# A change to a kernel

A Trainium2 kernel in raw Bass. Each change is traced through the code before it is run; then its result is given, and at the end why.

## The inputs

From the reference program:

~~~python
kernel_name = 'mk_macaron_d1_jaxref_r8_3975e0'
_drawn_inputs = setup_inputs
def setup_inputs(seed: int=0):
    np.random.seed(seed)
    _w = jnp.asarray
    def _L0_attn_setup():
        import jax, jax.numpy as jnp
        import numpy as np
        HEADS = 16
        KV_HEADS = 4
        DIM_HEAD = 128
        DIM = 256
        ROPE_BASE = 10000.0
        def rotate_half(t):
            t1, t2 = jnp.split(t, 2, axis=-1)
            return jnp.concatenate((-t2, t1), axis=-1)
        def apply_rotary(t, cos, sin):
            return t * cos + rotate_half(t) * sin
        key = jax.random.key(seed)
        ks = jax.random.split(key, 6)
        b, n = (4, 128)
        s = 1.0 / np.sqrt(DIM)
        x = jax.random.normal(ks[0], (b, n, DIM), dtype=jnp.float32)
        Wq = jax.random.normal(ks[1], (DIM, HEADS * DIM_HEAD), dtype=jnp.float32) * s
        Wk = jax.random.normal(ks[2], (DIM, KV_HEADS * DIM_HEAD), dtype=jnp.float32) * s
        Wv = jax.random.normal(ks[3], (DIM, KV_HEADS * DIM_HEAD), dtype=jnp.float32) * s
        Wo = jax.random.normal(ks[4], (HEADS * DIM_HEAD, DIM), dtype=jnp.float32) * s
        head_scale = 1.0 + 0.02 * jax.random.normal(ks[5], (1, HEADS, 1, 1), dtype=jnp.float32)
        return {'x': x, 'Wq': Wq, 'Wk': Wk, 'Wv': Wv, 'Wo': Wo, 'head_scale': head_scale}
    _L0_attn_in = _L0_attn_setup()
    def _L0_ffn_setup():
        import jax, jax.numpy as jnp
        import numpy as np
        D_MODEL = 256
        D_EXPERT = 1024
        EPS = 1e-08
        def ternary_quant(w):
            scale = jnp.mean(jnp.abs(w)) + EPS
            q = jnp.clip(jnp.round(w / scale), -1.0, 1.0) * scale
            return w + jax.lax.stop_gradient(q - w)
        key = jax.random.key(seed)
        k_x, k_up, k_gate, k_down = jax.random.split(key, 4)
        std_in = 1.0 / np.sqrt(D_MODEL)
        std_exp = 1.0 / np.sqrt(D_EXPERT)
        return {'x': jax.random.normal(k_x, (4, 256, D_MODEL), dtype=jnp.float32), 'W_up': jax.random.normal(k_up, (D_EXPERT, D_MODEL), dtype=jnp.float32) * std_in, 'W_gate': jax.random.normal(k_gate, (D_EXPERT, D_MODEL), dtype=jnp.float32) * std_in, 'W_down': jax.random.normal(k_down, (D_MODEL, D_EXPERT), dtype=jnp.float32) * std_exp}
    _L0_ffn_in = _L0_ffn_setup()
    _d = {'L0_attn_x': _L0_attn_in['x'], 'L0_attn_Wq': _L0_attn_in['Wq'], 'L0_attn_Wk': _L0_attn_in['Wk'], 'L0_attn_Wv': _L0_attn_in['Wv'], 'L0_attn_Wo': _L0_attn_in['Wo'], 'L0_attn_head_scale': _L0_attn_in['head_scale'], 'L0_ffn_W_up': _L0_ffn_in['W_up'], 'L0_ffn_W_gate': _L0_ffn_in['W_gate'], 'L0_ffn_W_down': _L0_ffn_in['W_down']}
    _x0 = _d['L0_attn_x']
    _d['L0_attn_x'] = jax.random.normal(jax.random.fold_in(jax.random.key(seed), 1), (16, 256, 256), dtype=_x0.dtype)
    del _x0
    return _d
def setup_inputs(seed=0):
    import zlib
    import numpy as np
    out = dict(_drawn_inputs(seed))
    spreads = {}
    factors = {}
    for name, (base, spread) in spreads.items():
        noise = np.random.default_rng([zlib.crc32(name.encode()), seed]).standard_normal(out[name].shape)
        drawn = base * np.exp(spread * noise) if base else spread * noise
        out[name] = jnp.asarray(drawn.astype(out[name].dtype))
    for name, factor in factors.items():
        out[name] = (out[name] * factor).astype(out[name].dtype)
    return out
~~~

## The kernel

This version passes the check below. Parts that the changes do not touch are left out, as marked.

~~~python
from contextlib import ExitStack
import numpy as np
import concourse.bass as bass
from concourse import mybir
F32 = mybir.dt.float32
F16 = mybir.dt.float16
BF16 = mybir.dt.bfloat16
ALU = mybir.AluOpType
ACT = mybir.ActivationFunctionType
AX = mybir.AxisListType
BATCH, SEQ, D = 16, 256, 256
HEADS, KV, DH = 16, 4, 128
E = 1024
TOK = BATCH * SEQ
P = 128
DC = D // P
FC = E // P
TILE = 512
TILES = TOK // TILE
SUB = TILE // P
PAIRS = HEADS // 2
STEPS = BATCH * PAIRS
# ... lines 23 to 26 left out
VS = 2.0 ** -8
PS = 2.0 ** 12
HSC = 2.0 ** -5
MASKED = -1e36
def program(nc, x, wq, wk, wv, wo, hscale, wu, wg, wd, cos_t, sin_t, out):
    ctx = ExitStack()
    with ctx:
# ... lines 34 to 37 left out
        def sem(name):
            return ctx.enter_context(nc.semaphore(name))
        X = sb("X", [P, TOK // P * D], F32)
        XH = sb("XH", [P, DC, TOK], F16)
        XL = sb("XL", [P, DC, TOK], F16)
        TU = sb("TU", [P, DC, E], F16)
        TG = sb("TG", [P, DC, E], F16)
        TD = sb("TD", [P, FC, D], F16)
        WQH, WQL = (sb(n, [P, DC, HEADS * DH], F16) for n in ("WQH", "WQL"))
        WKH, WKL = (sb(n, [P, DC, KV * DH], F16) for n in ("WKH", "WKL"))
        WVH, WVL = (sb(n, [P, DC, KV * DH], F16) for n in ("WVH", "WVL"))
        WOH, WOL = (sb(n, [P, HEADS, D], F16) for n in ("WOH", "WOL"))
        ARENA = sb("ARENA", [P, 8192], F32)
        RQ, RO = ARENA[:, 0:4096], ARENA[:, 4096:8192]
        OH = ARENA[:, 0:2048].bitcast(F16)
        OL = ARENA[:, 2048:4096].bitcast(F16)
        XN7 = ARENA[:, 4096:5120].rearrange("p (b n) -> p b n", b=4)
        IDF = sb("IDF", [P, P], F32)
        MASK = sb("MASK", [P, 2 * P], F32)
        SCR = sb("SCR", [P, 9216], F32)
        RU, RG, RD = X[:, 4096:6144], X[:, 6144:8192], SCR[:, 4096:6144]
        RK, RV = SCR[:, 7168:8192], SCR[:, 8192:9216]
        def pieces(lo, hi, dt, b):
            a = SCR[:, lo:hi]
            return (a.bitcast(dt) if dt is not F32 else a).rearrange("p (b n) -> p b n", b=b)
        SG, H32 = pieces(0, 1024, F32, 2), pieces(1024, 2048, F32, 2)
        HH, HL = pieces(2048, 3072, F16, 4), pieces(3072, 4096, F16, 4)
        XN = pieces(6144, 7168, F32, 4)
# ... lines 66 to 75 stand in the diff
        ST = sb("ST", [P, 4, 6], F32)
        MV = sb("MV", [P, 4, 2], F32)
        VE = sb("VE", [P, 4], F32)
        RSTD = sb("RSTD", [P, 4], F32)
        NEGHALF = sb("NEGHALF", [P, 4], F32)
        WARM = sb("WARM", [P, 2], F32)
        HS = sb("HS", [P, HEADS], F32)
        PSUMS = sb("PSUMS", [P, 4], F32)
        FTOT = sb("FTOT", [P, 4], F32)
# ... lines 85 to 102 left out
        NM = sb("NM", [P, 2, 4], F32)
        RS = sb("RS", [P, 2, 4], F32)
        RI = sb("RI", [P, 2, 4], F32)
        bank = [pb(f"bank{i}") for i in range(8)]
        UB, GB, YB, TB = bank[0:2], bank[2:4], bank[4:6], bank[6:8]
        PJ, SBK, OB, WB = bank[0:2], bank[2:4], bank[4], bank[5]
        xin = [sem(f"x_in{i}") for i in range(4)]
        ffn_raw = [sem(f"ffn_raw{i}") for i in range(3)]
        attn_raw, hs_in, tab_in = sem("attn_raw"), sem("hs_in"), sem("tab_in")
        consts = sem("consts_ready")
        neghalf = sem("neghalf_ready")
        f_part = [sem(f"f_partial{i}") for i in range(3)]
        tern = [sem(f"ternary_ready{i}") for i in range(3)]
        f_tot, f_sc, tern_a, less = (sem(n) for n in ("f_total", "f_scales", "tern_first_cmp", "tern_cmp"))
        a_sc_dve = sem("a_scale_steps")
        hs_mul, a_part, a_tot, a_sc = sem("wo_head_scaled"), sem("a_partial"), sem("a_total"), sem("a_scales")
        w_hi, w_ready = sem("w_hi"), sem("attn_weights_ready")
        ln_st, ln_mv, ln_ve, ln_rs, ln_xn, ln_t, ln_xh, ln_xl = (
            sem("ln_" + n) for n in ("stats", "meanvar", "vareps", "rstd", "xn", "turned", "xh", "xl"))
        ff = [{n: sem(f"{n}_{l}") for n in ("u_done", "g_done", "silu_done", "h_done", "hh_done", "hl_done",
                                            "down_done", "y_done", "x_done")} for l in range(2)]
        half_done, out_done = sem("last_sums_half_done"), sem("out_done")
        proj, swap, mul, add, qk_hi, qk_lo, v_hi, v_lo = (
# ... lines 126 to 133 stand in the diff
        ov = out.rearrange("b (t p) d -> p (b t) d", p=P)
        XV = X[:, :].rearrange("p (j d) -> p j d", d=D)
        def wait(eng, s, value):
            if not isinstance(value, int) or value > 0:
                eng.wait_ge(s, value)
        def wait_alone(eng, s, value):
            if not isinstance(value, int):
                value = eng.to_reg(value)
                eng.wait_ge(consts, 5)
# ... lines 143 to 145 left out
        CUTS = [(RQ, WQH, WQL, 1024, 0), (RK, WKH, WKL, 256, 1), (RV, WVH, WVL, 256, 2), (RO, WOH, WOL, 1024, 3)]
# ... lines 147 to 152 left out
        def quarter(i, q):
            raw, t = ((RU, TU), (RG, TG), (RD, TD))[i]
            if i < 2:
                cut = lambda a: a[:, :, q * 256:(q + 1) * 256]
                return cut(raw.rearrange("p (c e) -> p c e", c=DC)), cut(t)
            return raw[:, q * 512:(q + 1) * 512], flat(t)[:, q * 512:(q + 1) * 512]
        def real(b, i, lag):
            return not isinstance(b, int) or 0 <= PAIRS * b + i - lag < STEPS
        def ln_jobs(n):
            if isinstance(n, int) and n == 0:
                return [(-1, 3, 5, 1, 1)]
            if isinstance(n, int) and n == TILES - 1:
                return [(4, 5, 6, 2 * n, n - 1)]
            return [(0, 1, 2, 2 * n, n + 1), (4, 5, 6, 2 * n + 1, n - 1)]
        def ends(b):
            return None if isinstance(b, int) and not 0 <= b - 2 < BATCH else b - 2
        def batches(eng, body):
            body(0)
            body(1)
# ... lines 172 to 179 stand in the diff
                body(n)
        block = ctx.enter_context(nc.Block())
        @block.sync
        def _(sp):
            sp.dma_start(XV[:, 0:4, :], xv[:, 0:4, :]).then_inc(xin[0], 16)
            sp.dma_start(RU, wu.rearrange("(c p) e -> p c e", p=P)).then_inc(ffn_raw[0], 16)
            sp.dma_start(RG, wg.rearrange("(c p) e -> p c e", p=P)).then_inc(ffn_raw[1], 16)
            sp.dma_start(RD, wd.rearrange("(c p) d -> p c d", p=P)).then_inc(ffn_raw[2], 16)
            sp.dma_start(XV[:, 4:8, :], xv[:, 4:8, :]).then_inc(xin[1], 16)
            sp.dma_start(XV[:, 8:12, :], xv[:, 8:12, :]).then_inc(xin[2], 16)
            sp.dma_start(RK, wk.rearrange("(c p) e -> p c e", p=P)).then_inc(attn_raw, 16)
            sp.dma_start(RV, wv.rearrange("(c p) e -> p c e", p=P)).then_inc(attn_raw, 16)
            sp.dma_start(RQ, wq.rearrange("(c p) e -> p c e", p=P)).then_inc(attn_raw, 16)
            sp.dma_start(RO, wo.rearrange("(h p) d -> p h d", p=P)).then_inc(attn_raw, 16)
# ... lines 194 to 199 stand in the diff
            for half in range(2):
                j = TOK // P - SUB + 2 * half
                sp.wait_ge(ff[1]["x_done"], j + 2)
                sp.dma_start(ov[:, j:j + 2, :], XV[:, j:j + 2, :]).then_inc(out_done, 16)
            sp.wait_ge(out_done, 16 * (TILES + 1))
        @block.gpsimd
        def _(gp):
            gp.memset(NEGHALF[:, :], -0.5).then_inc(neghalf, 1)
            gp.memset(PMAX[:, :], 0.0).then_inc(consts, 1)
            gp.memset(IDF[:, :], 0.0).then_inc(consts, 1)
            gp.memset(MASK[:, :], 0.0).then_inc(consts, 1)
            gp.wait_ge(consts, 3)
            gp.affine_select(out=IDF[:, :], in_=IDF[:, :], compare_op=ALU.not_equal, fill=1.0, base=0,
                             pattern=[[-1, P]], channel_multiplier=1).then_inc(consts, 1)
            gp.affine_select(out=MASK[:, P:2 * P], in_=MASK[:, P:2 * P], compare_op=ALU.is_ge, fill=MASKED, base=0,
                             pattern=[[-1, P]], channel_multiplier=1).then_inc(consts, 1)
            def rstd(q):
                wait(gp, ln_xn, 4 * q)
                wait_alone(gp, ln_mv, 4 * q + 4)
                gp.tensor_scalar(VE[:, :], MV[:, :, 1], 1.0 / LNS ** 2, EPS / LNS ** 2, ALU.mult, ALU.add).then_inc(ln_ve, 1)
                gp.wait_ge(ln_ve, q + 1)
                gp.tensor_tensor(RSTD[:, :], VE[:, :], NEGHALF[:, :], ALU.pow).then_inc(ln_rs, 1)
            def compare(f):
                for i, q in LESS[f]:
                    gp.wait_ge(f_sc, (1, 4, 6)[i])
                    raw, t = quarter(i, q)
                    gp.tensor_scalar(t, raw, FNEG[:, i:i + 1], None, ALU.is_lt).then_inc(less, 1)
            def ffn(layer, n, jobs):
                s = ff[layer]
                for f in range(FC):
                    gp.wait_ge(s["hh_done"], FC * n + f + 1)
                    gp.tensor_tensor(HL[:, f % 4, :], H32[:, f % 2, :], HH[:, f % 4, :], ALU.subtract).then_inc(s["hl_done"], 1)
# ... lines 232 to 236 left out
                    if layer == 0 and isinstance(n, int) and (n, f) == (2, 6):
                        gp.wait_ge(a_part, 11)
                        gp.partition_all_reduce(AMAX[:, :], PM4[:, :], P, bass.bass_isa.ReduceOp.max).then_inc(a_tot, 1)
                    if layer == 1 and isinstance(n, int) and n == 0 and f == 0:
                        rows_rstd(BATCH - 1)
            def rope_add(r, m):
                wait(gp, qk_lo, r - 1)
                gp.wait_ge(mul, r + 1)
                gp.tensor_tensor(QK[:, m, :], M1[:, m, :], M2[:, m, :], ALU.add).then_inc(add, 1)
            def rope_lo(r, m, hi, lo):
                gp.wait_ge(qk_hi, r + 1)
                gp.tensor_tensor(lo, QK[:, m, :], hi, ALU.subtract).then_inc(qk_lo, 1)
            def rows_rstd(e):
                wait_alone(gp, a_mv, 2 * e + 2)
                gp.tensor_scalar(VE[:, 0:2], MV[:, 0:2, 1], 1.0 / LNS ** 2, EPS / LNS ** 2, ALU.mult, ALU.add).then_inc(a_ve, 1)
                gp.wait_ge(a_ve, e + 1)
                gp.tensor_tensor(RSTD[:, 0:2], VE[:, 0:2], NEGHALF[:, 0:2], ALU.pow).then_inc(a_rs, 1)
            def norm(e, par):
# ... lines 255 to 263 stand in the diff
                    u, t = 2 * b + g, PAIRS * b + i
                    r, m = 5 * u + 1 + k, (5 * g + 1 + k) % 2
                    if real(b, i, 0):
                        if k == 0:
                            if isinstance(b, int) and b + i == 0:
                                gp.wait_ge(ff[0]["down_done"], FC * TILES - 2)
                            rope_add(r - 1, 1 - m)
                        if isinstance(b, int) and b + i == 0:
                            gp.wait_ge(ff[0]["down_done"], FC * TILES)
                        rope_add(r, m)
                    if real(b, i, 2):
                        norm(t - 2, i % 2)
                    if real(b, i, 0):
# ... lines 277 to 279 left out
                    if i == 0 and ends(b) is not None:
                        rows_rstd(ends(b))
                    if isinstance(b, int) and (b, i) == (0, 0):
                        rstd(2 * TILES - 1)
            gp.wait_ge(neghalf, 1)
            rstd(0)
            for i in range(3):
                if i == 2:
                    compare(-1)
                gp.wait_ge(f_part[i], 1)
                gp.partition_all_reduce(FTOT[:, i:i + 1], PSUMS[:, i:i + 1], P, bass.bass_isa.ReduceOp.add).then_inc(f_tot, 1)
# ... lines 291 to 299 left out
        def _(act):
# ... lines 301 to 303 left out
            def ln_hi(q, tile, banks=TB):
                for c in range(DC):
                    act.wait_ge(ln_t, 2 * q + c + 1)
                    act.copy(XH[:, c, bass.ds(tile * TILE, TILE)], banks[c][:, :]).then_inc(ln_xh, 1)
            def ffn(layer, n, jobs):
                s = ff[layer]
                for f in range(FC):
                    j = FC * n + f
                    act.wait_ge(s["u_done"], j + 1)
                    wait(act, s["h_done"], j - 1)
                    act.activation(SG[:, f % 2, :], UB[f % 2][:, :], ACT.Silu, scale=SU16[:, 0:1]).then_inc(s["silu_done"], 1)
                    if layer == 0 and isinstance(n, int) and n + f == 0:
# ... lines 316 to 318 left out
                    wait(act, s["down_done"], j - 3)
                    act.copy(HH[:, f % 4, :], H32[:, f % 2, :]).then_inc(s["hh_done"], 1)
                    for _, _, ft, q, tile in jobs:
                        if f == ft:
                            ln_hi(q, tile)
                    if layer == 0:
                        weights(n, f)
# ... lines 326 to 332 stand in the diff
                    if f == 0:
                        act.wait_ge(hs_in, 16)
                        act.wait_ge(attn_raw, 64)
                    for h in range(2 * f, 2 * f + 2):
                        act.mul(RO[:, h * D:(h + 1) * D], RO[:, h * D:(h + 1) * D], HS[:, h:h + 1]).then_inc(hs_mul, 1)
                if not isinstance(n, int) and f in (1, 3, 4, 5):
                    act.wait_ge(a_sc, 1)
                    raw, hi, _, size, c = CUTS[(1, 3, 4, 5).index(f)]
# ... lines 341 to 347 stand in the diff
            act.activation(flat(TU), RU, ACT.Abs, accum_out=PSUMS[:, 0:1]).then_inc(f_part[0], 1)
            ln_hi(0, 0)
            act.wait_ge(ffn_raw[1], 16)
            act.activation(flat(TG), RG, ACT.Abs, accum_out=PSUMS[:, 1:2]).then_inc(f_part[1], 1)
            act.wait_ge(f_sc, 1)
            for n in range(CUT0):
                ffn(0, n, ln_jobs(n))
            with act.Fori(CUT0, TILES - 1) as n:
                ffn(0, n, ln_jobs(n))
            ffn(0, TILES - 1, ln_jobs(TILES - 1))
            def rope_swap(r, m, bk):
                wait(act, add, r - 1)
                for d, s in ((0, 64), (64, 0)):
                    last = act.copy(M2[d:d + 64, m, :], bk[s:s + 64, :])
                last.then_inc(swap, 1)
            def batch(b):
                for i in range(PAIRS):
                    g, k = divmod(i, 4)
                    u, t = 2 * b + g, PAIRS * b + i
                    if real(b, i, 0):
                        r, m = 5 * u + 1 + k, (5 * g + 1 + k) % 2
                        if k == 0:
                            act.wait_ge(proj, 6 * u + 1)
                            if isinstance(b, int) and b + i == 0:
                                act.wait_ge(ff[0]["hl_done"], FC * TILES - 1)
                            rope_swap(r - 1, 1 - m, PJ[0])
                        act.wait_ge(proj, 6 * u + 2 + k)
                        if isinstance(b, int) and b + i == 0:
                            act.wait_ge(ff[0]["hl_done"], FC * TILES)
                        rope_swap(r, m, PJ[(k + 1) % 2])
                        if isinstance(b, int) and b + i == 0:
# ... lines 379 to 412 stand in the diff
                            wait(act, s_done, 8 * u - 8)
                            act.copy(KH[:, g, :], QK[:, 1 - m, :]).then_inc(qk_hi, 1)
                        act.wait_ge(add, r + 1)
                        wait(act, s_done, 2 * t - 2)
                        act.copy(QH[:, i % 2, :], QK[:, m, :]).then_inc(qk_hi, 1)
                    if isinstance(b, int) and (b, i) == (0, 3):
# ... lines 419 to 422 left out
        def _(pe):
            def turn(q, rows=XN, banks=TB):
                wait(pe, ln_xl, 2 * q)
                for s in range(SUB):
                    pe.wait_ge(ln_xn, 4 * q + s + 1)
                for c in range(DC):
                    for s in range(SUB):
                        last = pe.transpose(banks[c][:, s * P:(s + 1) * P], rows[:, s, c * P:(c + 1) * P], IDF[:, :])
                    last.then_inc(ln_t, 1)
            def up(layer, n, f):
                s = ff[layer]
                j = FC * n + f
                cols = bass.ds(n * TILE, TILE)
# ... lines 436 to 438 left out
                wait(pe, s["silu_done"], j - 1)
                for a, xs in enumerate((XH, XL)):
                    if making and f == 0:
                        pe.wait_ge((ln_xh, ln_xl)[a], 2)
                    for c in range(DC):
                        last = pe.matmul(UB[f % 2][:, :], TU[:, c, f * P:(f + 1) * P], xs[:, c, cols],
                                         start=a + c == 0, stop=a + c == 2)
                last.then_inc(s["u_done"], 1)
                if making:
                    pe.wait_ge(tern[1], f // 2 + 1)
                wait(pe, s["h_done"], j - 1)
                for a, xs in enumerate((XH, XL)):
                    for c in range(DC):
                        last = pe.matmul(GB[f % 2][:, :], TG[:, c, f * P:(f + 1) * P], xs[:, c, cols],
                                         start=a + c == 0, stop=a + c == 2)
                last.then_inc(s["g_done"], 1)
            def down(layer, n, f):
# ... lines 456 to 458 left out
                if f == 0:
                    wait(pe, s["x_done"], SUB * n)
                if isinstance(n, int) and n == 0:
                    if layer == 0 and f % 2 == 0:
                        pe.wait_ge(tern[2], f // 2 + 1)
                    if layer == 1 and f == 0:
                        pe.wait_ge(x2, 2 * BATCH)
                for sub in range(SUB):
                    for a, hs in enumerate((HH, HL)):
                        last = pe.matmul(YB[sub // 2][:, (sub % 2) * D:(sub % 2 + 1) * D], hs[:, f % 4, sub * P:(sub + 1) * P],
                                         TD[:, f, :], start=f == 0 and a == 0 and sub % 2 == 0,
                                         stop=f == FC - 1 and a == 1, skip_group_check=True)
                    if layer == 1 and isinstance(n, int) and (n, f, sub) == (TILES - 1, FC - 1, 1):
                        last.then_inc(half_done, 1)
                last.then_inc(s["down_done"], 1)
            def pairs(dst, lh, ll, rh, rl, n, start, stop):
                todo = [(l, r, c) for l, r in ((lh, rh), (lh, rl), (ll, rh)) for c in range(n)]
                for x, (l, r, c) in enumerate(todo):
                    last = pe.matmul(dst, l(c), r(c), start=start and x == 0, stop=stop and x == len(todo) - 1,
                                     skip_group_check=True)
                return last
            def project_qk(dst, wh, wl, h0, b):
                cols = bass.ds(b * SEQ, SEQ)
                for hh in range(2):
                    w = slice((h0 + hh) * DH, (h0 + hh + 1) * DH)
                    last = pairs(dst[:, hh * SEQ:(hh + 1) * SEQ], lambda c: wh[:, c, w], lambda c: wl[:, c, w],
                                 lambda c: XH[:, c, cols], lambda c: XL[:, c, cols], DC, hh == 0, hh == 1)
                last.then_inc(proj, 1)
# ... lines 487 to 502 left out
            pe.wait_ge(consts, 5)
# ... lines 504 to 508 left out
            with pe.Fori(CUT0, TILES - 1) as n:
# ... lines 510 to 513 left out
            def project_v(dst, b, g):
                for j in range(2):
                    rows = bass.ds(b * SEQ + j * P, P)
                    w = slice(g * 256, g * 256 + 256)
                    last = pairs(dst[:, j * 256:(j + 1) * 256], lambda c: XH[:, c, rows], lambda c: XL[:, c, rows],
                                 lambda c: WVH[:, c, w], lambda c: WVL[:, c, w], DC, j == 0, j == 1)
                last.then_inc(proj, 1)
            def scores(t, i, u):
                pe.wait_ge(qk_lo, 5 * u + i % 4 + 2)
                g, kv = i // 4, i % 4 // 2
                for hh in range(2):
                    wait(pe, ex, 2 * t + hh - 1)
                    bk = SBK[hh]
                    for blk, (lo, hi) in enumerate(BLOCKS):
                        q = [a[:, i % 2, hh * SEQ + blk * P:hh * SEQ + (blk + 1) * P] for a in (QH, QL)]
# ... lines 529 to 566 stand in the diff
                    wait(pe, x2, 2 * (b - 1))
                for h in (2 * i, 2 * i + 1):
                    for j in range(2):
                        rows = slice(h * SEQ + j * P, h * SEQ + (j + 1) * P)
                        last = pairs(WB[:, j * 256:(j + 1) * 256], lambda c: OH[:, rows], lambda c: OL[:, rows],
                                     lambda c: WOH[:, h, :], lambda c: WOL[:, h, :], 1, h == 0 and j == 0, h == HEADS - 1 and j == 1)
                if i == PAIRS - 1:
                    last.then_inc(w_done, 1)
            def batch(b):
                for i in range(PAIRS):
                    g, k = divmod(i, 4)
                    u, t = 2 * b + g, PAIRS * b + i
                    unit = lambda lag: 2 * b + (i - lag) // 4
                    if real(b, i, 0):
                        if k == 0:
                            wait(pe, mul, 5 * u)
                            if not isinstance(b, int) or b + i > 0:
                                project_qk(PJ[0], WKH, WKL, 2 * g, b)
                            wait(pe, v_lo, u)
                        else:
                            pe.wait_ge(mul, 5 * u + k)
                        if isinstance(b, int) and b + i == 0:
                            pe.wait_ge(ff[0]["silu_done"], FC * TILES)
                        project_qk(PJ[(k + 1) % 2], WQH, WQL, 8 * g + 2 * k, b)
                        if isinstance(b, int) and b + i == 0:
                            for f in range(FC - LAG, FC):
# ... lines 593 to 612 stand in the diff
                        output(b, i)
            batches(pe, batch)
            ffn(1, 0, [], False)
            with pe.Fori(1, TILES) as n:
                ffn(1, n, [], True)
            for f in range(FC - LAG, FC):
                down(1, TILES - 1, f)
        @block.vector
        def _(ve):
            def stats(q, tile):
                for s in range(SUB):
                    ve.bn_stats(ST[:, s, :], X[:, bass.ds(tile * (SUB * D) + s * D, D)]).then_inc(ln_st, 1)
# ... lines 625 to 627 left out
            def center(q, tile, rows=XN):
                ve.wait_ge(ln_rs, q + 1)
                wait(ve, ln_t, 2 * q)
                for s in range(SUB):
                    ve.tensor_scalar(rows[:, s, :], X[:, bass.ds(tile * (SUB * D) + s * D, D)], MV[:, s, 0:1],
                                     RSTD[:, s:s + 1], ALU.subtract, ALU.mult).then_inc(ln_xn, 1)
            def ln_lo(q, tile, banks=TB):
                for c in range(DC):
                    cols = bass.ds(tile * TILE, TILE)
                    ve.wait_ge(ln_xh, 2 * q + c + 1)
                    ve.tensor_tensor(XL[:, c, cols], banks[c][:, :], XH[:, c, cols], ALU.subtract).then_inc(ln_xl, 1)
            def residual(layer, tile):
                s = ff[layer]
                last = layer == 1 and isinstance(tile, int) and tile == TILES - 1
# ... lines 642 to 645 left out
                for sub in range(SUB):
                    if last and sub == 2:
                        ve.wait_ge(s["down_done"], FC * TILES)
                    rows = X[:, bass.ds(tile * (SUB * D) + sub * D, D)]
                    ve.scalar_tensor_tensor(rows, YB[sub // 2][:, (sub % 2) * D:(sub % 2 + 1) * D], CY[:, 0:1], rows,
                                            ALU.mult, ALU.add).then_inc(s["x_done"], 1)
            def ffn(layer, n, jobs, prev):
                s = ff[layer]
                for f in range(FC):
# ... lines 655 to 657 left out
                    wait(ve, s["hl_done"], j - 1)
                    ve.scalar_tensor_tensor(H32[:, f % 2, :], SG[:, f % 2, :], CS[:, 0:1], GB[f % 2][:, :],
                                            ALU.mult, ALU.mult).then_inc(s["h_done"], 1)
# ... lines 661 to 678 left out
            def weights(n, f):
# ... lines 680 to 694 left out
                elif f in (2, 4, 5, 6):
                    i = (2, 4, 5, 6).index(f)
                    raw, hi, lo, size, c = CUTS[i]
                    cols = bass.ds((n - CUT0) * size, size)
# ... lines 699 to 701 left out
            def ternary(f):
                for i, q in TERNARY[f]:
# ... lines 704 to 711 left out
                    ve.scalar_tensor_tensor(t, raw, FHALF[:, i:i + 1], t, ALU.is_gt, ALU.subtract).then_inc(tern[i], 1)
# ... lines 713 to 716 left out
            def ternary_scale(i):
# ... lines 718 to 721 left out
                for dst, by in outs:
                    last = ve.tensor_scalar(dst[:, i:i + 1], FTOT[:, i:i + 1], by / (D * E), by * 1e-8, ALU.mult, ALU.add)
                last.then_inc(f_sc, 1)
                ve.wait_ge(f_sc, (1, 4, 6)[i])
                if i == 0:
                    ve.reciprocal(FREC[:, 0:1], FSC[:, 0:1]).then_inc(f_sc, 1)
                    ve.wait_ge(f_sc, 2)
                    ve.tensor_scalar(CS[:, :], FREC[:, 0:1], HSC, None, ALU.mult).then_inc(f_sc, 1)
                if i == 1:
                    ve.tensor_tensor(CY0[:, :], FSC[:, 0:1], FSC[:, 1:2], ALU.mult).then_inc(f_sc, 1)
                    ve.wait_ge(f_sc, 5)
                if i == 2:
                    ve.tensor_tensor(CY[:, :], CY0[:, :], FSC[:, 2:3], ALU.mult).then_inc(f_sc, 1)
                    ve.wait_ge(f_sc, 7)
            def scales():
# ... lines 737 to 741 left out
                ve.tensor_tensor(CW0[:, :], AMG[:, 2:3], AMG[:, 3:4], ALU.mult).then_inc(a_sc_dve, 1)
# ... lines 743 to 745 left out
                ve.tensor_scalar(AFAC[:, :], AREC[:, :], WTOP, None, ALU.mult).then_inc(a_sc, 1)
            ve.wait_ge(xin[0], 16)
            stats(0, 0)
            ve.wait_ge(consts, 5)
# ... lines 750 to 762 left out
            def rope_mul(r, m, bk):
                wait(ve, add, r - 1)
                ve.wait_ge(swap, r + 1)
                two = lambda a: a.rearrange("p (h n) -> p h n", h=2)
                for dst, src, tb in ((M1[:, m, :], bk[:, :], COS), (M2[:, m, :], M2[:, m, :], SIN)):
                    last = ve.tensor_tensor(two(dst), two(src), tb[:, :].unsqueeze(1).to_broadcast([P, 2, SEQ]), ALU.mult)
                last.then_inc(mul, 1)
            def batch(b):
                for i in range(PAIRS):
                    g, k = divmod(i, 4)
                    u, t = 2 * b + g, PAIRS * b + i
                    r, m = 5 * u + 1 + k, (5 * g + 1 + k) % 2
                    if i == 0 and ends(b) is not None:
                        rows_residual(ends(b))
                    if k == 0 and real(b, i, 0):
                        rope_mul(r - 1, 1 - m, PJ[0])
                    if real(b, i, 2):
                        e, par = t - 2, i % 2
                        for hh in range(2):
                            wait_alone(ve, s_done, 2 * e + hh + 1)
                            for blk, (lo, hi) in enumerate(BLOCKS):
                                c = 2 * hh + blk
                                last = ve.tensor_tensor_reduce(SBK[hh][:, lo:hi], SBK[hh][:, lo:hi], MASK[:, 256 - (hi - lo):256],
                                                               SCQ[:, 0:1], 3e38, ALU.add, ALU.min, NM[:, par, c:c + 1])
                            last.then_inc(mx, 1)
                    if real(b, i, 0):
                        rope_mul(r, m, PJ[(k + 1) % 2])
                    if isinstance(b, int) and (b, i) == (0, 0):
                        residual(0, TILES - 1)
                        ve.wait_ge(ff[0]["x_done"], SUB * TILES)
# ... lines 793 to 820 stand in the diff
                        ln_lo(2 * TILES - 1, TILES - 1, YB)
                    if isinstance(b, int) and (b, i) == (0, 2):
                        center(2 * TILES - 1, TILES - 1, XN7)
            def rows_residual(e):
                ve.wait_ge(w_done, e + 1)
                for j in range(2):
                    rows = X[:, bass.ds(e * (2 * D) + j * D, D)]
                    ve.scalar_tensor_tensor(rows, WB[:, j * 256:(j + 1) * 256], CW[:, 0:1], rows, ALU.mult, ALU.add).then_inc(x2, 1)
            def rows_stats(e):
                for j in range(2):
                    wait_alone(ve, x2, 2 * e + j + 1)
                    ve.bn_stats(ST[:, j, :], X[:, bass.ds(e * (2 * D) + j * D, D)]).then_inc(a_st, 1)
                for j in range(2):
                    wait_alone(ve, a_st, 2 * e + j + 1)
                    ve.bn_aggr(MV[:, j, :], ST[:, j, :]).then_inc(a_mv, 1)
            def rows_center(e):
                ve.wait_ge(a_rs, e + 1)
                for j in range(2):
                    ve.tensor_scalar(XN2[:, j, :], X[:, bass.ds(e * (2 * D) + j * D, D)], MV[:, j, 0:1], RSTD[:, j:j + 1],
                                     ALU.subtract, ALU.mult).then_inc(a_xn, 1)
# ... lines 841 to 847 stand in the diff
                if f in (4, 6):
                    for c in range(DC):
                        rows_lo(BATCH - 1, (f - 4) // 2, c)
            batches(ve, batch)
            rows_residual(BATCH - 1)
            rows_stats(BATCH - 1)
            ffn(1, 0, [], False)
            with ve.Fori(1, TILES) as n:
                ffn(1, n, [], True)
            residual(1, TILES - 1)
def rotary_tables():
    inv = (1.0 / np.float32(10000.0) ** (np.arange(0, DH, 2, dtype=np.float32) / np.float32(DH))).astype(np.float32)
    ang = (np.arange(SEQ, dtype=np.float32)[None, :] * inv[:, None]).astype(np.float32)
# ... lines 861 to 863 left out
def kernel(**inputs):
# ... lines 865 to 868 left out
    get = lambda n: np.asarray(inputs[n])
# ... lines 870 to 882 left out
~~~

## The check

Each version is built for the chip and then run in the instruction-level simulator with its race detector on. The run must end, and the outputs must be finite and agree with the reference within bounds. A version can fail by a data race, a semaphore race, a deadlock, NaN or inf, wrong values, a read of memory that it has not written, or a refusal by the build. The simulator fills memory that was never written with NaN and refuses most reads of bytes that still belong to an earlier tile.

## Change 1, to the kernel above

~~~diff
--- before.py
+++ after.py
@@ -66,10 +66,10 @@
         M1, M2, QK = pieces(0, 1024, F32, 2), pieces(1024, 2048, F32, 2), pieces(2048, 3072, F32, 2)
         QH, QL = pieces(3072, 3584, F16, 2), pieces(3584, 4096, F16, 2)
         KH, KL = pieces(4096, 4608, F16, 2), pieces(4608, 5120, F16, 2)
-        VH, VL = pieces(5120, 5376, F16, 2), pieces(5376, 5632, F16, 2)
-        EX = SCR[:, 5632:7168].rearrange("p (b h n) -> p b h n", b=2, h=2)
-        PH = SCR[:, 7168:7936].bitcast(F16).rearrange("p (b h n) -> p b h n", b=2, h=2)
-        PL = SCR[:, 7936:8704].bitcast(F16).rearrange("p (b h n) -> p b h n", b=2, h=2)
+        VH, VL = (ARENA[:, lo:lo + 512].bitcast(F16).rearrange("p (g n) -> p g n", g=2) for lo in (6656, 7168))
+        EX = SCR[:, 5632:7168].rearrange("p (b n) -> p b n", b=2)
+        PR = ARENA[:, 5120:6656].bitcast(F16).rearrange("p (b n) -> p b n", b=2)
+        PT = SCR[:, 7168:8704].bitcast(F16).rearrange("p (b k n) -> p b k n", b=2, k=12)
         XN2 = pieces(8704, 9216, F32, 2)
         COS = sb("COS", [P, 256], F32)
         SIN = sb("SIN", [P, 256], F32)
@@ -126,8 +126,9 @@
             sem(n) for n in ("proj_done", "rope_swapped", "rope_mul", "rope_add", "qk_hi", "qk_lo", "v_hi", "v_lo"))
         s_done, mx, ex, rcp, pn = (
             sem(n) for n in ("scores_done", "max_done", "exp_done", "recip_done", "probs_normed"))
-        pt_t, p_hi, p_lo, o_done, oh, ol = (
-            sem(n) for n in ("probs_turned", "probs_hi", "probs_lo", "o_done", "o_hi", "o_lo"))
+        pt_t = [sem(f"probs_turned{i}") for i in range(2)]
+        row_t, p_hi, p_lo, o_done, oh, ol = (
+            sem(n) for n in ("rows_turned", "probs_hi", "probs_lo", "o_done", "o_hi", "o_lo"))
         w_done, x2, a_st, a_mv, a_ve, a_rs, a_xn, a_xh, a_xl = (
             sem("at_" + n) for n in ("wo_done", "x2", "stats", "meanvar", "vareps", "rstd", "xn", "xh", "xl"))
         xv = x.rearrange("b (t p) d -> p (b t) d", p=P)
@@ -172,8 +173,6 @@
             with eng.Fori(2, BATCH) as b:
                 body(b)
             body(BATCH)
-        def turned_rows(j):
-            return 2 * STEPS + 2 * j
         def for_tiles(eng, body):
             body(0)
             with eng.Fori(1, TILES) as n:
@@ -194,6 +193,18 @@
             sp.wait_ge(tern[0], 4)
             sp.wait_ge(tern[1], 4)
             sp.dma_start(XV[:, 12:32, :], xv[:, 12:32, :]).then_inc(xin[3], 16)
+            def turn_probs(par):
+                sp.dma_start_transpose(PT[:, par, :, :], PR[:, par, :]).then_inc(pt_t[par], 16)
+            for e in range(2):
+                sp.wait_ge(p_lo, e + 1)
+                turn_probs(e)
+            with sp.Fori(1, STEPS // 2) as m:
+                for par in range(2):
+                    ready, used = sp.to_reg(2 * m + par + 1), sp.to_reg(2 * m + par - 1)
+                    sp.wait_ge(consts, 5)
+                    sp.wait_ge(p_lo, ready)
+                    sp.wait_ge(o_done, used)
+                    turn_probs(par)
             with sp.Fori(0, TILES - 1) as n:
                 sp.wait_ge(ff[1]["x_done"], n * SUB + SUB)
                 sp.dma_start(ov[:, bass.ds(n * SUB, SUB), :], XV[:, bass.ds(n * SUB, SUB), :]).then_inc(out_done, 16)
@@ -255,9 +266,9 @@
                 wait_alone(gp, rcp, e + 1)
                 for hh in range(2):
                     for blk, (lo, hi) in enumerate(BLOCKS):
-                        c = 2 * hh + blk
-                        last = gp.tensor_scalar(EX[:, par, hh, lo:hi], EX[:, par, hh, lo:hi], RI[:, par, c:c + 1], PS, ALU.mult, ALU.mult)
-                    last.then_inc(pn, 1)
+                        c, lo, hi = 2 * hh + blk, 384 * hh + lo, 384 * hh + hi
+                        last = gp.tensor_scalar(EX[:, par, lo:hi], EX[:, par, lo:hi], RI[:, par, c:c + 1], PS, ALU.mult, ALU.mult)
+                last.then_inc(pn, 1)
             def batch(b):
                 for i in range(PAIRS):
                     g, k = divmod(i, 4)
@@ -326,7 +337,7 @@
                     if layer == 1 and isinstance(n, int) and n == 0 and f in (3, 5):
                         j = (f - 3) // 2
                         for c in range(DC):
-                            act.wait_ge(pt_t, turned_rows(1 + j) + c + 1)
+                            act.wait_ge(row_t, 4 * (BATCH - 1) + 2 * j + c + 1)
                             rows_hi(BATCH - 1, j, c)
             def weights(n, f):
                 if isinstance(n, int) and n == 1:
@@ -341,7 +352,7 @@
                     cols = bass.ds((n - CUT0) * size, size)
                     act.mul(flat(hi)[:, cols], raw[:, cols], AFAC[:, c:c + 1]).then_inc(w_hi, 1)
             def rows_hi(e, j, c):
-                act.copy(XH[:, c, bass.ds(e * SEQ + j * P, P)], TB[c][:, 384:512]).then_inc(a_xh, 1)
+                act.copy(XH[:, c, bass.ds(e * SEQ + j * P, P)], TB[c][:, 0:P]).then_inc(a_xh, 1)
             act.wait_ge(neghalf, 1)
             act.activation(WARM[:, 0:1], NEGHALF[:, 0:1], ACT.Silu)
             act.wait_ge(ffn_raw[0], 16)
@@ -379,34 +390,32 @@
                             act.activation(WARM[:, 1:2], NEGHALF[:, 0:1], ACT.Exp)
                     if real(b, i, 2):
                         e, par = t - 2, i % 2
-                        wait(act, pt_t, 2 * e - 2)
+                        wait(act, p_lo, e - 1)
                         for hh in range(2):
                             act.wait_ge(mx, 2 * e + hh + 1)
                             for blk, (lo, hi) in enumerate(BLOCKS):
                                 c = 2 * hh + blk
-                                last = act.activation(EX[:, par, hh, lo:hi], SBK[hh][:, lo:hi], ACT.Exp, bias=NM[:, par, c:c + 1],
+                                last = act.activation(EX[:, par, 384 * hh + lo:384 * hh + hi], SBK[hh][:, lo:hi], ACT.Exp, bias=NM[:, par, c:c + 1],
                                                       scale=-1.0, accum_out=RS[:, par, c:c + 1])
                             last.then_inc(ex, 1)
-                    if real(b, i, 4):
-                        e = t - 4
+                    if real(b, i, 5):
+                        e = t - 5
                         act.wait_ge(o_done, e + 1)
-                        h = 2 * ((i - 4) % PAIRS) * SEQ
+                        h = 2 * ((i - 5) % PAIRS) * SEQ
                         act.mul(OH[:, h:h + 2 * SEQ], OB[:, :], 1.0 / PS).then_inc(oh, 1)
                     if k == 3 and real(b, i, 0):
                         act.wait_ge(proj, 6 * u + 6)
-                        wait(act, o_done, 4 * u)
-                        act.mul(VH[:, :, :].rearrange("p j n -> p (j n)"), PJ[1][:, :], VS).then_inc(v_hi, 1)
-                    rows = i in (2, 3) and ends(b) is not None
-                    for hh in range(2):
-                        if real(b, i, 3):
-                            e = t - 3
-                            act.wait_ge(pt_t, 2 * e + hh + 1)
-                            wait(act, o_done, e - 1)
-                            act.copy(PH[:, (i - 3) % 2, hh, :], TB[hh][:, 0:384]).then_inc(p_hi, 1)
-                        elif rows:
-                            act.wait_ge(pt_t, turned_rows(0) + hh + 1)
-                        if rows:
-                            rows_hi(ends(b), i - 2, hh)
+                        wait(act, o_done, 4 * u - 4)
+                        act.mul(VH[:, g, :], PJ[1][:, :], VS).then_inc(v_hi, 1)
+                    if real(b, i, 3):
+                        e, par = t - 3, (i - 3) % 2
+                        act.wait_ge(pn, e + 1)
+                        wait(act, pt_t[par], 16 * (4 * b + (i - 3) // 2))
+                        act.copy(PR[:, par, 0:768], EX[:, par, :]).then_inc(p_hi, 1)
+                    if i in (2, 3) and ends(b) is not None:
+                        for c in range(DC):
+                            act.wait_ge(row_t, 4 * ends(b) + 2 * (i - 2) + c + 1)
+                            rows_hi(ends(b), i - 2, c)
                     if real(b, i, 0):
                         if k == 0:
                             act.wait_ge(add, r)
@@ -529,38 +538,25 @@
                         k = [a[:, g, kv * SEQ:kv * SEQ + hi - lo] for a in (KH, KL)]
                         last = pairs(bk[:, lo:hi], lambda c: q[0], lambda c: q[1], lambda c: k[0], lambda c: k[1], 1, blk == 0, blk == 1)
                     last.then_inc(s_done, 1)
-            def values(t, i, u):
-                kv = i % 4 // 2
+            def values(t, i, u, done):
+                g, kv = i // 4, i % 4 // 2
                 pe.wait_ge(v_lo, u + 1)
                 wait(pe, ol, t)
-                vs = slice(kv * DH, (kv + 1) * DH)
+                pe.wait_ge(pt_t[i % 2], done)
+                v = [[a[:, g, (2 * j + kv) * DH:(2 * j + kv + 1) * DH] for j in range(2)] for a in (VH, VL)]
                 for hh in range(2):
-                    pe.wait_ge(p_lo, 2 * t + hh + 1)
-                    ph, pl = PH[:, i % 2, hh, :], PL[:, i % 2, hh, :]
+                    ph, pl = (PT[:, i % 2, b0 + 3 * hh:b0 + 3 * hh + 3, :].rearrange("p k n -> p (k n)") for b0 in (0, 6))
                     o = hh * SEQ
-                    pairs(OB[:, o:o + 256], lambda c: VH[:, 0, vs], lambda c: VL[:, 0, vs],
+                    pairs(OB[:, o:o + 256], lambda c: v[0][0], lambda c: v[1][0],
                           lambda c: ph[:, 0:256], lambda c: pl[:, 0:256], 1, hh == 0, False)
-                    last = pairs(OB[:, o + 128:o + 256], lambda c: VH[:, 1, vs], lambda c: VL[:, 1, vs],
+                    last = pairs(OB[:, o + 128:o + 256], lambda c: v[0][1], lambda c: v[1][1],
                                  lambda c: ph[:, 256:384], lambda c: pl[:, 256:384], 1, False, hh == 1)
                 last.then_inc(o_done, 1)
-            def turn_probs(t, i, e, j):
-                for hh in range(2):
-                    wait(pe, p_lo, 2 * t + hh - 1)
-                    if e is not None and j in (1, 2):
-                        pe.wait_ge(a_xl, 4 * e + 2 * j + hh - 1)
-                    pe.wait_ge(pn, 2 * t + hh + 1)
-                    for blk in range(3):
-                        last = pe.transpose(TB[hh][:, blk * P:(blk + 1) * P], EX[:, i % 2, hh, blk * P:(blk + 1) * P], IDF[:, :])
-                    if e is not None and j in (0, 1):
-                        pe.wait_ge(a_xn, 2 * e + j + 1)
-                        last = pe.transpose(TB[hh][:, 384:512], XN2[:, j, hh * P:(hh + 1) * P], IDF[:, :])
-                    last.then_inc(pt_t, 1)
             def turn_rows(e, j):
-                pe.wait_ge(p_lo, 2 * STEPS)
-                pe.wait_ge(a_xl, 4 * e + 2 * j)
+                wait(pe, a_xl, 4 * e + 2 * j)
                 pe.wait_ge(a_xn, 2 * e + j + 1)
                 for c in range(DC):
-                    pe.transpose(TB[c][:, 384:512], XN2[:, j, c * P:(c + 1) * P], IDF[:, :]).then_inc(pt_t, 1)
+                    pe.transpose(TB[c][:, 0:P], XN2[:, j, c * P:(c + 1) * P], IDF[:, :]).then_inc(row_t, 1)
             def output(b, i):
                 pe.wait_ge(ol, PAIRS * (b - 1) + i + 1)
                 if i == 0:
@@ -593,20 +589,18 @@
                                 down(0, TILES - 1, f)
                     if real(b, i, 2):
                         scores(t - 2, (i - 2) % PAIRS, unit(2))
-                    if isinstance(b, int) and b == BATCH and i in (2, 3):
-                        output(b, 2 * i - 2)
-                        output(b, 2 * i - 1)
-                    if real(b, i, 4):
-                        if isinstance(b, int) and (b, i) == (0, 4):
+                    if isinstance(b, int) and b == BATCH:
+                        for pair in {2: (2, 3), 3: (4,), 4: (5,)}.get(i, ()):
+                            output(b, pair)
+                    if real(b, i, 5):
+                        if isinstance(b, int) and (b, i) == (0, 5):
                             pe.wait_ge(ln_xl, 4 * TILES)
-                        values(t - 4, (i - 4) % PAIRS, unit(4))
+                        values(t - 5, (i - 5) % PAIRS, unit(5), 16 * (4 * b + (i - 5) // 2 + 1))
                     if real(b, i, 0) and k == 3:
                         pe.wait_ge(mul, 5 * u + 4)
                         project_v(PJ[1], b, g)
-                    if real(b, i, 3):
-                        turn_probs(t - 3, (i - 3) % PAIRS, ends(b), i - 2)
-                    elif i == 3 and ends(b) is not None:
-                        turn_rows(ends(b), 1)
+                    if i in (2, 3) and ends(b) is not None:
+                        turn_rows(ends(b), i - 2)
                     if isinstance(b, int) and (b, i) == (0, 3):
                         turn(2 * TILES - 1, XN7, YB)
                     if not isinstance(b, int) or 0 < b < BATCH or b == BATCH and i in (0, 1, 6, 7):
@@ -793,28 +787,25 @@
                         stats(2 * TILES - 1, TILES - 1)
                     if real(b, i, 2):
                         ve.wait_ge(ex, 2 * e + 2)
-                        wait(ve, pn, 2 * e - 2)
+                        wait(ve, pn, e - 1)
                         ve.reciprocal(RI[:, par, :], RS[:, par, :]).then_inc(rcp, 1)
-                    if real(b, i, 4):
-                        ve.wait_ge(oh, t - 3)
-                        h = 2 * ((i - 4) % PAIRS) * SEQ
+                    if real(b, i, 5):
+                        ve.wait_ge(oh, t - 4)
+                        h = 2 * ((i - 5) % PAIRS) * SEQ
                         ve.scalar_tensor_tensor(OL[:, h:h + 2 * SEQ], OB[:, :], 1.0 / PS, OH[:, h:h + 2 * SEQ],
                                                 ALU.mult, ALU.subtract).then_inc(ol, 1)
                     if k == 3 and real(b, i, 0):
                         ve.wait_ge(v_hi, u + 1)
-                        ve.scalar_tensor_tensor(VL[:, :, :].rearrange("p j n -> p (j n)"), PJ[1][:, :], VS,
-                                                VH[:, :, :].rearrange("p j n -> p (j n)"), ALU.mult, ALU.subtract).then_inc(v_lo, 1)
+                        ve.scalar_tensor_tensor(VL[:, g, :], PJ[1][:, :], VS, VH[:, g, :], ALU.mult, ALU.subtract).then_inc(v_lo, 1)
                     if i == 1 and ends(b) is not None:
                         rows_center(ends(b))
-                    for hh in range(2):
-                        if i in (2, 3) and ends(b) is not None:
-                            ve.wait_ge(a_xh, 4 * ends(b) + 2 * (i - 2) + hh + 1)
-                        if real(b, i, 3):
-                            ve.wait_ge(p_hi, 2 * (t - 3) + hh + 1)
-                            par = (i - 3) % 2
-                            ve.tensor_tensor(PL[:, par, hh, :], TB[hh][:, 0:384], PH[:, par, hh, :], ALU.subtract).then_inc(p_lo, 1)
-                        if i in (2, 3) and ends(b) is not None:
-                            rows_lo(ends(b), i - 2, hh)
+                    if real(b, i, 3):
+                        ve.wait_ge(p_hi, t - 2)
+                        par = (i - 3) % 2
+                        ve.tensor_tensor(PR[:, par, 768:1536], EX[:, par, :], PR[:, par, 0:768], ALU.subtract).then_inc(p_lo, 1)
+                    if i in (2, 3) and ends(b) is not None:
+                        for c in range(DC):
+                            rows_lo(ends(b), i - 2, c)
                     if i == 0 and ends(b) is not None:
                         rows_stats(ends(b))
                     if isinstance(b, int) and (b, i) == (0, 3):
@@ -841,7 +832,7 @@
             def rows_lo(e, j, c):
                 cols = bass.ds(e * SEQ + j * P, P)
                 ve.wait_ge(a_xh, 4 * e + 2 * j + c + 1)
-                ve.tensor_tensor(XL[:, c, cols], TB[c][:, 384:512], XH[:, c, cols], ALU.subtract).then_inc(a_xl, 1)
+                ve.tensor_tensor(XL[:, c, cols], TB[c][:, 0:P], XH[:, c, cols], ALU.subtract).then_inc(a_xl, 1)
             def last_rows(f):
                 if f == 1:
                     rows_center(BATCH - 1)
~~~

### Trace

1. Hunks in order.
 - Buffers: `VH`, `VL` move from SCR 5120:5632 to ARENA 6656:7168 and 7168:7680, with a leading `g`. `EX` keeps SCR 5632:7168, flat per parity. `PH`/`PL` become `PR` (ARENA 5120:6656) and `PT` (SCR 7168:8704).
 - Semaphores: `pt_t` becomes a pair, `row_t` is new, `turned_rows` goes.
 - SP: `turn_probs` DMA transposes, two peeled and a `Fori(1, STEPS // 2)`.
 - GpSimd `norm`: flat indices, one `pn` per step.
 - ACT: `row_t` waits, `TB[c][:, 0:P]`, exp waits `p_lo`, OH lag 5, VH by `g`, `PR` hi copy.
 - PE: `values` reads `PT` at lag 5, `turn_probs` goes, `turn_rows` on banks 6 and 7, final `output` calls respread.
 - DVE: `pn`, `oh`, `p_hi` counts, `VL` by `g`, `PR` lo half, `rows_lo` columns.

2. Shapes. `PR` is 1536 fp32 words, so 3072 fp16, two parities of 1536. `PT` is 1536 words, 2 x 12 x 128 fp16. `VH` is 512 words, 1024 fp16, two groups of 512. `EX` is 2 x 768 fp32. ARENA above 7680 stays free, `XN7` ends at 5120 where `PR` starts, and `PT` ends at 8704 where `XN2` starts. No tensor grows.

3. Does the transposed layout match `values`? `PR` holds hi in 0:768 and lo in 768:1536, each 384 per head. `PT` blocks are therefore hi 3*hh..3*hh+2 and lo 6+3*hh..; `b0 in (0, 6)` picks these. The old code transposed the same three 128-column blocks of each head, and its matmuls read 0:256 with the first V half and 256:384 with the second, as now. For V, `project_v` puts half j at j*256, with kv inside at kv*128, which is `(2 * j + kv) * DH`. The contents agree, given that `PT[:, k, :]` is the transpose of column block k, the shape reading `[128, 12, 128]` from `[128, 1536]`.

4. Is the DMA transpose legal? It is issued from SP, has 2-byte elements, 128 partitions, SBUF destination, and offsets in multiples of 32 bytes (7168*4, plus 3072 bytes per parity). These meet the constraints that the Trainium skill lists on the DMA page. The same page warns of silent corruption when two streams transpose at once; every transpose in the printed code is on SP, so there is one stream.

5. Counts on `pt_t[par]`. Step e is the (e//2+1)-th transpose of its parity.
 - PE: t=0 at b=0, i=5 waits 16*(0+0+1)=16. At b=1, i=0, t=3: parity 1, (-5)//2=-3, 16*(4-3+1)=32, second odd transpose, correct. At b=16, i=4, t=127: 16*(64-1+1)=1024, the 64th, correct. The local `i` passed, 3 and 7, has parity 1 too.
 - ACT: e=0 waits 0, skipped; e=2 (i=5) waits 16, the transpose of 0. At b=2, i=0, e=13: 16*(8-2)=96, six odd transposes, through e=11. Correct.
 
 Can two transposes of one parity be in flight and fill a count early? The Trainium skill's DMA page warns of exactly that with a shared semaphore. Transpose e+2 needs `p_lo` e+3, which needs ACT's copy e+2, which waits the full count of e. They never overlap.

6. SP loop: `ready` for e=2m+par is e+1, `used` is e-1. For m=1, par=0, e=2: `p_lo` >= 3, `o_done` >= 1, meaning values(0) has read `PT[0]`. For m=63, par=1, e=127: 128 and 126. The last increments are 128 each. `to_reg` then `wait_ge(consts, 5)` mirrors `wait_alone`; consts ends at 5, three memsets and two selects. The two peeled transposes have no `PT` reader before them.

7. `PR` and `EX` hazards. The copy to `PR[:, par, 0:768]` waits `pn` e+1 and the transpose of e-2. DVE writes 768:1536 after `p_hi` e+1 (`t - 2` with e=t-3), so it inherits both. SP waits `p_lo`, which follows `p_hi`. Exp(e) overwrites `EX[par]` after `p_lo` >= e-1, so step e-2 has been read by both ACT and DVE. Reciprocal waits `pn` >= e-1, so `RI` of e-2 is consumed; `RS` is covered by the same `p_lo` chain. In `norm`, does one increment on the last of four GpSimd instructions cover all? The GPSIMD page says an instruction completes when all eight cores have finished, and each core takes its share in order, so the fourth ends after the first three on each core.

8. V double buffering. VH for unit u goes to group u%2; its predecessor is u-2. ACT waits `o_done` >= 4u-4, all steps of units up to u-2. u=2: 4. `VL` follows `v_hi`, and PE waits `v_lo` u+1 with unit(5): t=3 at b=1, i=0 gives 2+(-5)//4=0, right. Hazard closed.

9. Who used the new ARENA bytes before? `RO` covers 4096:8192: DMA'd, scaled by ACT, cut in the layer 0 loop by ACT and DVE. First `PR` write is at b=0, i=3, after `pn` 1, which needs `rcp` from DVE issued long after its cuts; VH there follows `proj` and `add`, which depend on later DVE `mul`. The hidden weight lines only appear in layer 0. `PT` bytes were `RK`/`RV`, also cut then, and SP waits `p_lo` from DVE. No unordered reuse is printed.

10. TB after removal of the probability turns. First use is `turn_rows(0, 0)` at b=2. PE has passed `wait_ge(ln_xl, 4 * TILES)` at (0, 5), so old TB readers are finished. That wait still precedes the first `values`, the first write of bank 4, after the YB turn at (0, 3); WB, bank 5, starts at b=1. Then e, j waits `a_xl` 4e+2j, all earlier drains. `row_t` target 4e+2j+c+1 equals the increment count; for e=15, j=1, c=1 it is 64. The old `p_lo` wait in `turn_rows` guarded TB reads that no longer exist. The left-out ffn lines must call `turn_rows(BATCH - 1, j)`; they are not printed, yet they are not in the diff and its signature is unchanged.

11. Lag 5 on OH. Batch b pair p is written at iteration p+5, after `o_done`; `output(b, p)` reading the previous batch's pair is issued at iteration p on PE, and matmuls complete in order, so the read precedes. `output(b, i)` waits `ol` of a step whose values ran at i-3. In b=16: i=2 emits pairs 2 and 3, pair 3 having its values at i=0; i=3 pair 4 (values at 1); i=4 pair 5 (at 2); i=6, 7 pairs 6, 7 (at 3, 4). Pairs 0 to 7 each appear once.

12. Deadlock? At iteration with step t, PE values(t-5) needs SP's transpose of t-5, which needs `p_lo` of t-5, made by DVE two iterations earlier, and `o_done` of t-7. ACT's copy t-3 needs the norm done one iteration earlier and transpose t-5, which needs only older values. Exp t-2 needs `p_lo` of t-4, earlier. `turn_rows` needs `a_xn` from DVE at i=1. At i=2 and 3, DVE waits for `a_xh`, ACT for `row_t`, PE for earlier results only. Every edge points backwards. SP's output loop comes after the transposes, with no consumer before them.

13. Weighing. Riskiest new access is the SP transpose into `PT[:, par]` while PE may still read it; `sp.wait_ge(o_done, used)` with e-1 closes it, and the read of `PR` is closed by ACT's `pt_t[par]` wait. What remains is builder behaviour: the form of `dma_start_transpose` with a three-dimensional output. No fault follows from the printed lines, so the forecast is a pass.

Verdict before the run: it passes the check (chance of passing: 80 in 100).

### Result

The version passed the check.

## Why change 1 passed

A near version failed with a semaphore race:

~~~text
SemaphoreRace: SP (I-68) increments semaphore 170:probs_turned from 16 to 32 and is not ordered after PE (I-3219)'s wait for it >= 16, which can be met by SP (I-66) (incremented it to 16) and also by this update: on hardware the wait may pass after either.
~~~

From that version to this one:

~~~diff
--- before.py
+++ after.py
@@ -127,6 +127,7 @@
         s_done, mx, ex, rcp, pn = (
             sem(n) for n in ("scores_done", "max_done", "exp_done", "recip_done", "probs_normed"))
-        pt_t, row_t, p_hi, p_lo, o_done, oh, ol = (
-            sem(n) for n in ("probs_turned", "rows_turned", "probs_hi", "probs_lo", "o_done", "o_hi", "o_lo"))
+        pt_t = [sem(f"probs_turned{i}") for i in range(2)]
+        row_t, p_hi, p_lo, o_done, oh, ol = (
+            sem(n) for n in ("rows_turned", "probs_hi", "probs_lo", "o_done", "o_hi", "o_lo"))
         w_done, x2, a_st, a_mv, a_ve, a_rs, a_xn, a_xh, a_xl = (
             sem("at_" + n) for n in ("wo_done", "x2", "stats", "meanvar", "vareps", "rstd", "xn", "xh", "xl"))
@@ -193,13 +194,16 @@
             sp.wait_ge(tern[1], 4)
             sp.dma_start(XV[:, 12:32, :], xv[:, 12:32, :]).then_inc(xin[3], 16)
-            def turn_probs(e, par):
+            def turn_probs(par):
+                sp.dma_start_transpose(PT[:, par, :, :], PR[:, par, :]).then_inc(pt_t[par], 16)
+            for e in range(2):
                 sp.wait_ge(p_lo, e + 1)
-                wait(sp, o_done, e - 1)
-                sp.dma_start_transpose(PT[:, par, :, :], PR[:, par, :]).then_inc(pt_t, 16)
-            for e in range(2):
-                turn_probs(e, e)
+                turn_probs(e)
             with sp.Fori(1, STEPS // 2) as m:
                 for par in range(2):
-                    turn_probs(2 * m + par, par)
+                    ready, used = sp.to_reg(2 * m + par + 1), sp.to_reg(2 * m + par - 1)
+                    sp.wait_ge(consts, 5)
+                    sp.wait_ge(p_lo, ready)
+                    sp.wait_ge(o_done, used)
+                    turn_probs(par)
             with sp.Fori(0, TILES - 1) as n:
                 sp.wait_ge(ff[1]["x_done"], n * SUB + SUB)
@@ -407,5 +411,5 @@
                         e, par = t - 3, (i - 3) % 2
                         act.wait_ge(pn, e + 1)
-                        wait(act, pt_t, 16 * (e - 1))
+                        wait(act, pt_t[par], 16 * (4 * b + (i - 3) // 2))
                         act.copy(PR[:, par, 0:768], EX[:, par, :]).then_inc(p_hi, 1)
                     if i in (2, 3) and ends(b) is not None:
@@ -535,9 +539,9 @@
                         last = pairs(bk[:, lo:hi], lambda c: q[0], lambda c: q[1], lambda c: k[0], lambda c: k[1], 1, blk == 0, blk == 1)
                     last.then_inc(s_done, 1)
-            def values(t, i, u):
+            def values(t, i, u, done):
                 g, kv = i // 4, i % 4 // 2
                 pe.wait_ge(v_lo, u + 1)
                 wait(pe, ol, t)
-                pe.wait_ge(pt_t, 16 * t + 16)
+                pe.wait_ge(pt_t[i % 2], done)
                 v = [[a[:, g, (2 * j + kv) * DH:(2 * j + kv + 1) * DH] for j in range(2)] for a in (VH, VL)]
                 for hh in range(2):
@@ -592,5 +596,5 @@
                         if isinstance(b, int) and (b, i) == (0, 5):
                             pe.wait_ge(ln_xl, 4 * TILES)
-                        values(t - 5, (i - 5) % PAIRS, unit(5))
+                        values(t - 5, (i - 5) % PAIRS, unit(5), 16 * (4 * b + (i - 5) // 2 + 1))
                     if real(b, i, 0) and k == 3:
                         pe.wait_ge(mul, 5 * u + 4)
~~~

The easiest place to break was the count that `values` waits on. SP issues transpose 1 without waiting for step 0 to be consumed, because the peeled loop waits only `sp.wait_ge(p_lo, e + 1)`.

In the near version both transposes raised one `pt_t`. The message names PE (I-3219)'s wait for 16, which SP (I-66) meets, and SP (I-68), which raises it from 16 to 32 with no order after that wait. Its `wait(sp, o_done, e - 1)` is empty for e=1, and later lets transpose e+1 run before step e is consumed.

Here `turn_probs(par)` raises `pt_t[par]`. The next increment of the same semaphore belongs to e+2. It waits `o_done` for e+1, reached only after PE has passed its wait for e. It also waits `p_lo` for e+3, which follows ACT's copy e+2 and hence ACT's wait on transpose e. Both waiters are ordered before the next increment, and their targets were recounted per parity, for example 32 for e=3.

The deciding rule is behind the message: an increment that a wait did not count must be ordered after that wait or after the increments that it counted. The Trainium skill's DMA page agrees: two in-flight DMAs sharing a semaphore can fill a count early. The near version on a chip is not run.

The trace in hindsight. The forecast was right. Steps 5 and 6 decided it. Step 5 asked whether two transposes of one parity could fill a count early and closed it through `p_lo` and ACT's wait; step 6 gave the `o_done` bound, e-1 for step e, that orders PE's wait too.

Recounted: `pt_t` targets 16, 32, 1024 and 96, SP's bounds 3 and 1, then 128 and 126, and 64 for `row_t`.

Step 9 rests partly on left-out weight lines, step 10 on the unprinted call of `turn_rows(BATCH - 1, j)`, and step 7's count of four on the unprinted `BLOCKS`. Step 13's doubt about the three-dimensional transpose output is settled: it builds and gives right values in the simulator.

To carry over. When DMA transposes replace engine work in a double buffer, check that each next increment of a completion semaphore is ordered after every wait for the previous count, or after the increments that such a wait counted. A semaphore per buffer half works when reuse of that half already waits for its readers.
